# A change to a kernel

A Trainium2 kernel in raw Bass. Each change is traced through the code before it is run; then its result is given, and at the end why.

## The inputs

From the reference program:

~~~python
kernel_name = 'mk_xattn_ffn_d1_seqx_r8_a53ef8'
~~~

The reference program's inputs, by name, type and shape:

~~~text
x: float32 [16, 256, 128]
ctx_1024: float32 [16, 64, 128]
mask_BxS2_ik0: int32 [16, 64]
L0_xattn_Wq: float32 [128, 128]
L0_xattn_Wk: float32 [128, 128]
L0_xattn_Wv: float32 [128, 128]
L0_xattn_Wo: float32 [128, 128]
L0_ffn_gate_w: float32 [8, 128]
L0_ffn_wi_gate: float32 [8, 512, 128]
L0_ffn_wi_up: float32 [8, 512, 128]
L0_ffn_wo: float32 [8, 128, 512]
~~~

## The kernel

This version passes the check below. Parts that the changes do not touch are left out, as marked.

~~~python
from contextlib import ExitStack
import concourse.bass as bass
import numpy as np
from concourse import mybir
F32 = mybir.dt.float32
F32R = mybir.dt.float32r
BF16 = mybir.dt.bfloat16
I32 = mybir.dt.int32
U32 = mybir.dt.uint32
ALU = mybir.AluOpType
ACT = mybir.ActivationFunctionType
AX = mybir.AxisListType
P = 128
B, LQ, LK, D = 16, 256, 64, 128
HEADS, DPH = 16, 8
GROUPS, HG = 4, 4
TOKENS = B * LQ
TILES = TOKENS // P
E, F, TOPK = 8, 512, 2
CAP = int(TOKENS / E * 1.25)
ESLOTS = TOPK * CAP
SLOTS = E * ESLOTS
STILES = ESLOTS // P
ROW = 132
EPS = 1e-5
BIG = float(2.0 ** 127)
SCALE = DPH ** -0.5
ONE_ROW = 96
NROW = ONE_ROW + 1 + HEADS
FT = F // P
CHUNKS = [(0, 4), (4, 3), (7, 3)]
KBUF = 4
VROW = 2 * 144
BLOCKS = [(0, 3), (3, 4), (7, 3), (10, 2), (12, 1), (13, 1), (14, 1), (15, 1)]
ROUTED = {first + n + 2: m for m, (first, n) in enumerate(BLOCKS)}
POINTS = [(0,), (1,), (2,), (3,), (4,), (5,), (), (), (), (6, 7), (8, 9), (10, 11, 12, 13, 14, 15)]
DRAIN = [(), (0, 1, 2, 3, 4, 5), (), (), (6, 7, 8, 9, 10, 11, 12, 13, 14, 15), (), (), (), (), (), (), ()]
SENDS = {6: 2, 7: 2, 8: 1, 9: 1, 10: 3, 11: 3, 12: 2, 13: 3, 14: 3, 15: 3, 16: 3, 17: 2, 18: 2, 19: 2}
WARM = 36
PLACED = 16 * 4 * HG
C_IDENT = 0
C_KMASK = C_IDENT + P
C_VMASK = C_KMASK + GROUPS * HG
C_ORDER = C_VMASK + 2 * P
C_BASE = C_ORDER + E
C_LIMIT = C_BASE + TOPK * E
C_TRASH = C_LIMIT + TOPK
C_TOKEN = C_TRASH + TILES * TOPK
C_TRI = C_TOKEN + TILES
NCONST = C_TRI + P
# ... lines 51 to 76 left out
def program(nc, x, ctx, mask, wq, wk, wv, wo, gate, wgu, wdn, const, empty, zeros, out):
    slots = nc.dram_tensor("slots", [SLOTS + TOPK * TOKENS, ROW], F32, kind="Internal").ap()
    x_t = x.rearrange("(t p) d -> p t d", p=P)
    out_t = out[0:TOKENS, :].rearrange("(t p) d -> p t d", p=P)
    with ExitStack() as stack:
        def sb(name, shape, dt=F32, where=stack):
            return where.enter_context(nc.sbuf_tensor(name, shape, dt))
        def sem(name):
            return stack.enter_context(nc.semaphore(name))
        X = sb("X", [P, TILES, D])
        C = sb("C", [P, NCONST])
        W_RAW = [sb(f"w_raw{v}", [P, 2 * F + FT * D]) for v in range(2)]
        W_HI = [sb(f"w_hi{v}", [P, 2 * F], F32R) for v in range(2)]
        W_LO = [sb(f"w_lo{v}", [P, 2 * F], F32R) for v in range(2)]
        XL = [sb(f"xl{v}", [P, STILES, ROW]) for v in range(2)]
        IDX = [sb(f"idx{v}", [P, STILES], I32) for v in range(2)]
        part1 = ExitStack()
        def s1(name, shape, dt=F32):
            return sb(name, shape, dt, part1)
        TRI = s1("tri", [P, P], BF16)
        ONES = s1("ones", [P, P], BF16)
        CTX = s1("ctx", [P, B, LK])
        CTXM = s1("ctxm", [P, B, LK])
        CTX_HI = s1("ctx_hi", [P, B * LK], F32R)
        CTX_LO = s1("ctx_lo", [P, B * LK], F32R)
        MASKI = s1("maski", [P, B, LK], I32)
        MASKF = s1("maskf", [P, B, LK])
        ANY = s1("any", [P, B])
        NW = D + GROUPS * 96
        WQK = s1("wqk", [P, NW])
        WQK_HI = s1("wqk_hi", [P, NW], F32R)
        WQK_LO = s1("wqk_lo", [P, NW], F32R)
        SEL_HI = s1("sel_hi", [P, GROUPS, 3, 32], F32R)
        SEL_LO = s1("sel_lo", [P, GROUPS, 3, 32], F32R)
        WV = s1("wv", [P, D])
        WO = s1("wo", [P, D])
        GATE = s1("gate", [P, E])
        KC = s1("kc", [P, B, GROUPS, LK])
        V2 = s1("v2", [P, B, VROW])
        STATS = s1("stats", [P, TILES, 6])
        MV = s1("mv", [P, TILES, 2])
        VE = s1("ve", [P, TILES])
        RSTD = s1("rstd", [P, TILES])
        HALF = s1("half", [P, TILES])
        XN = [s1(f"xn{v}", [P, 2, D]) for v in range(2)]
        XT_HI = [s1(f"xt_hi{v}", [P, LQ], F32R) for v in range(2)]
        XT_LO = [s1(f"xt_lo{v}", [P, LQ], F32R) for v in range(2)]
        Q_HI = s1("q_hi", [P, LQ], F32R)
        Q_LO = s1("q_lo", [P, LQ], F32R)
        QS = [s1(f"qs{v}", [P, GROUPS, LQ], F32R) for v in range(2)]
        KS = s1("ks", [P, KBUF, GROUPS, HG * LK], F32R)
        MNEG = [s1(f"mneg{v}", [P, 2, 1 + HEADS]) for v in range(2)]
        PROBS = [s1(f"probs{v}", [P, GROUPS, 2, LQ]) for v in range(2)]
        LOGD = s1("logd", [P, LQ])
        GUESS = s1("guess", [P, LQ])
        ERR = s1("err", [P, LQ])
        RNEG = s1("rneg", [P, LQ])
        AT = s1("at", [P, LQ])
# ... lines 135 to 138 left out
        RALL = s1("rall", [P, TILES, ROW])
        X2T = [s1(f"x2t{v}", [P, LQ]) for v in range(2)]
        LOGIT = s1("logit", [P, TILES, E])
        R3 = s1("r3", [P, 8, TOPK * E])
        BEST = s1("best", [P, 8, 8])
        WHICH = s1("which", [P, 8, 8], U32)
        OH = s1("oh", [P, 8, TOPK, E], BF16)
        SEEN = s1("seen", [P, TOPK * E], BF16)
        ADDED = s1("added", [P, TOPK * E])
        DELTA = s1("delta", [P, 8])
        EXPD = s1("expd", [P, 8])
        DEN = s1("den", [P, 8])
        LIMIT = s1("limit", [P, 8, TOPK])
        PAST = s1("past", [P, 8, TOPK], I32)
        TRASH = s1("trash", [P, TILES, TOPK], I32)
        SLOT = s1("slot", [P, TILES, TOPK], I32)
        part1.close()
        part2 = ExitStack()
        def s2(name, shape, dt=F32):
            return sb(name, shape, dt, part2)
        EX_HI = [s2(f"ex_hi{v}", [P, ESLOTS], F32R) for v in range(2)]
        EX_LO = [s2(f"ex_lo{v}", [P, ESLOTS], F32R) for v in range(2)]
        SG = [s2(f"sg{v}", [P, 512]) for v in range(2)]
        H = [s2(f"h{v}", [P, FT, 512]) for v in range(2)]
        YS = [s2(f"ys{v}", [P, 4, D]) for v in range(2)]
        part2.close()
        BANK = [stack.enter_context(nc.psum_tensor(f"bank{i}", [P, 512], F32)) for i in range(8)]
        MX, ST, QP, DEN_PS, M0, M1 = BANK[0:2], BANK[2:4], BANK[4], BANK[5], BANK[6], BANK[7]
        OUT_PS = ST[1]
        K_PS = [MX[0], MX[1], QP, DEN_PS]
        GATE_PS, UP_PS, TB, Y_PS = BANK[0:2], BANK[2:4], BANK[4:6], BANK[6:8]
        const_in, mask_in, ctx_in, w_in = sem("const_in"), sem("mask_in"), sem("ctx_in"), sem("w_in")
# ... lines 171 to 173 left out
        raw_in = [sem(f"raw_in{v}") for v in range(2)]
# ... lines 175 to 198 left out
        w_hi_ready, w_ready = sem("w_hi_ready"), sem("w_ready")
        tb_full, ex_hi_ready, ex_ready, idx_ready = sem("tb_full"), sem("ex_hi_ready"), sem("ex_ready"), sem("idx_ready")
        g_full, u_full = sem("g_full"), sem("u_full")
        sg_ready, h_ready, dn_full, y_ready = sem("sg_ready"), sem("h_ready"), sem("dn_full"), sem("y_ready")
        returned = [sem(f"returned{v}") for v in range(2)]
        spare_in, stored = sem("spare_in"), sem("stored")
        IDENT = C[:, C_IDENT:C_IDENT + P]
        KMASK = C[:, C_KMASK:C_VMASK]
        VMASK = C[:, C_VMASK:C_ORDER].rearrange("p (s g c) -> p s g c", s=2, g=GROUPS)
        def over_batches(eng, step):
            for i in range(-1, B + 4):
                step(0, i)
        def ranks_of(m):
            return DEN_PS if BLOCKS[m][0] + BLOCKS[m][1] + 2 < B else MX[0]
        def has(it, off, ahead):
            return not isinstance(it, int) or 0 <= off + ahead < B
        def wait(eng, s, value):
            if not isinstance(value, int) or value > 0:
                eng.wait_ge(s, value)
        def held(eng, value):
            return value if isinstance(value, int) else eng.to_reg(value)
        def over_experts(eng, pair):
            pair(0, False)
            with eng.Fori(1, E // 2 - 1) as it:
                pair(it, False)
            pair(E // 2 - 1, True)
        RETURNS = [[sum(CHUNKS[m % 3][1] for m in range(n) if m % 2 == w) for w in range(2)] for n in range(7)]
        def first_rows(eng, c):
            t0, nt = CHUNKS[c]
            eng.dma_start(XL[0][:, t0:t0 + nt, :], slots[t0 * P:(t0 + nt) * P, :].rearrange("(t p) c -> p t c", p=P)).then_inc(xl_first[c], 16)
        def rows_loaded(eng, v, loads):
            if v == 0:
                wait(eng, xl_in[0], 16 * (loads - 1))
            else:
                eng.wait_ge(xl_in[1], 16 * loads)
        block = stack.enter_context(nc.Block())
        @block.sync
        def _(sp):
# ... lines 237 to 242 left out
            sp.dma_start(X[:, 0:8, :], x_t[:, 0:8, :]).then_inc(x_in[0], 16)
            sp.dma_start(C[:], const).then_inc(const_in, 16)
            sp.dma_start(WV[:], wv).then_inc(w_in, 16)
            for q in range(1, 4):
# ... lines 247 to 256 left out
            for v in range(2):
                sp.dma_start(W_RAW[v][:, 0:2 * F], wgu[v]).then_inc(raw_in[v], 16)
                sp.dma_start(W_RAW[v][:, 2 * F:], wdn[v]).then_inc(raw_in[v], 16)
            sp.wait_ge(k_used, 8)
            sp.wait_ge(ext_in, 64)
            def place_keys(j):
                b = slice(2 * j, 2 * j + 2)
                to = slice(2 * j % KBUF, 2 * j % KBUF + 2)
                done = keys_in[j % 2]
                sp.wait_ge(st_full, 4 * (2 * j - 2))
                for part in range(4):
                    for h in range(HG):
                        rows = slice(32 * part + DPH * h, 32 * part + DPH * h + DPH) if part < 3 else slice(ONE_ROW, ONE_ROW + 1)
                        sp.dma_start(KS[rows, to, :, h * LK:(h + 1) * LK].bitcast(F32), KC[rows, b, :, :]).then_inc(done, 16)
            def store_sums(i):
                sp.wait_ge(x1_ready, i + 1)
                sp.dma_start(out_t[:, 2 * i:2 * i + 2, :], X[:, 2 * i:2 * i + 2, :]).then_inc(stored, 16)
# ... lines 274 to 284 left out
            def pair(it, last):
                for v in range(2):
                    if last:
                        continue
                    sp.wait_ge(y_ready, 6 * it + 3 * v + 3)
                    e = 2 * it + (v + 2)
                    sp.dma_start(W_RAW[v][:, 0:2 * F], wgu[bass.ds(e, 1)].rearrange("a p f -> (a p) f")).then_inc(raw_in[v], 16)
                    sp.dma_start(W_RAW[v][:, 2 * F:], wdn[bass.ds(e, 1)].rearrange("a p f -> (a p) f")).then_inc(raw_in[v], 16)
                    sp.dma_start(XL[v][:], slots[bass.ds(e * ESLOTS, ESLOTS), :].rearrange("(t p) c -> p t c", p=P)
                                 ).then_inc(xl_in[v], 16)
            over_experts(sp, pair)
            sp.wait_ge(stored, 16 * B)
            sp.wait_ge(spare_in, 16)
            for w in range(2):
                sp.wait_ge(returned[w], 16 * 10 * (E // 2))
        @block.gpsimd
        def _(pool):
            nc.gpsimd.memset(KC[ONE_ROW:, :, :, :], 1.0).then_inc(pool_setup, 1)
            for v in range(2):
                ins = nc.gpsimd.memset(QS[v][ONE_ROW:ONE_ROW + 1, :, :].bitcast(F32), 1.0)
            ins.then_inc(pool_setup, 1)
            pool.wait_ge(pool_setup, 2)
            nc.gpsimd.memset(HALF[:], -0.5)
            nc.gpsimd.memset(ONES[:], 1.0)
            for v in range(2):
                nc.gpsimd.memset(MNEG[v][:], 1.0)
            nc.gpsimd.memset(RALL[:, :, D:ROW], 0.0)
            nc.gpsimd.memset(V2[:], 0.0).then_inc(v2_clear, 1)
            nc.gpsimd.memset(SEL_HI[:, :, 1, :].bitcast(F32), 0.0)
            nc.gpsimd.memset(SEL_LO[:].bitcast(F32), 0.0).then_inc(pool_setup, 1)
            pool.wait_ge(pool_setup, 3)
            pool.wait_ge(const_in, 16)
            ident_g = IDENT.rearrange("p (g c) -> p g c", g=GROUPS)
            for part, sel in ((0, SEL_HI), (2, SEL_HI), (1, SEL_LO)):
                ins = nc.gpsimd.tensor_copy(sel[:, :, part, :], ident_g)
            ins.then_inc(pool_setup, 1)
            nc.gpsimd.tensor_copy(TRI[:], C[:, C_TRI:C_TRI + P])
            nc.gpsimd.tensor_copy(SEEN[:], C[:, C_BASE:C_LIMIT])
            nc.gpsimd.tensor_copy(TRASH[:].rearrange("p t k -> p (t k)"), C[:, C_TRASH:C_TOKEN])
            nc.gpsimd.tensor_copy(RALL[:, :, D + 2], C[:, C_TOKEN:C_TOKEN + TILES]).then_inc(pool_setup, 1)
            def inverse_deviation(part, tiles):
                pool.wait_ge(ve_ready, part)
                nc.gpsimd.tensor_tensor(RSTD[:, tiles], VE[:, tiles], HALF[:, tiles], ALU.pow).then_inc(rstd_ready, 1)
            inverse_deviation(1, slice(0, 8))
            pool.wait_ge(const_in, 16)
            pool.wait_ge(k_used, 8)
            pool.wait_ge(ext_in, 64)
            def spread_keys(i):
                nc.gpsimd.tensor_tensor(
                    KS[0:NROW, i].rearrange("p g (h k) -> p g h k", h=HG),
                    KC[0:NROW, i].unsqueeze(2).to_broadcast([NROW, GROUPS, HG, LK]),
                    KMASK[0:NROW].rearrange("p (g h) -> p g h", g=GROUPS).unsqueeze(3).to_broadcast([NROW, GROUPS, HG, LK]),
                    ALU.mult).then_inc(ks_ready, 1)
            def inverse_deviation2(it, off):
                i, u = 2 * it + off, off % 2
                wait(pool, ve2_ready, i - 1)
                nc.gpsimd.tensor_tensor(RSTD2[u][:], VE2[u][:], HALF[:, 0:2], ALU.pow).then_inc(rstd2_ready, 1)
            def milestone(off, n):
                if off >= B:
                    return
                if n == 2:
                    pool.wait_ge(m_ready, 4 * off + 3)
                elif n == 3:
                    pool.wait_ge(at_ready, off)
                elif n == 4:
                    pool.wait_ge(x1_ready, off)
                elif n == 5 and off + 1 < B:
                    pool.wait_ge(m_ready, 4 * off + 5)
            def send(tile, off, n):
                for k in range(TOPK):
                    milestone(off, n + k)
                    nc.gpsimd.indirect_dma_start(
                        out=slots[:, :], out_offset=bass.IndirectOffsetOnAxis(ap=SLOT[:, tile, k:k + 1], axis=0),
                        in_=RALL[:, tile, :], in_offset=None).then_inc(sent[k], 16)
            def step(it, off):
                if has(it, off, -2):
# ... lines 361 to 367 left out
                for tile in range(first, first + SENDS.get(off, 0)):
                    if tile == 0:
                        pool.wait_ge(filled, 16 * E)
                    for m, (b0, n) in enumerate(BLOCKS):
                        if tile == 2 * b0:
                            pool.wait_ge(slot_ready, m + 1)
                    send(tile, off, TOPK * (tile - first))
            over_batches(pool, step)
            def split_weights(e, v, loads):
                loaded, used = held(pool, 32 * loads), held(pool, 12 * e - 12)
                pool.wait_ge(const_in, 16)
                pool.wait_ge(raw_in[v], loaded)
                wait(pool, u_full, used)
                nc.gpsimd.tensor_copy(W_HI[v][:], W_RAW[v][:, 0:2 * F]).then_inc(w_hi_ready, 1)
                pool.wait_ge(w_hi_ready, e + 1)
                nc.gpsimd.tensor_tensor(W_LO[v][:], W_RAW[v][:, 0:2 * F], W_HI[v][:].bitcast(F32), ALU.subtract
                                        ).then_inc(w_ready, 1)
            def pair(it, last):
                for v in range(2):
                    if not (last and v == 1) and not (isinstance(it, int) and it == 0 and v == 0):
                        split_weights(2 * it + (v + 1), 1 - v, it + (v + 1))
                    for w in range(2):
                        wait(pool, returned[w], 160 * it + 16 * RETURNS[3 * v][w])
                    for c, (t0, nt) in enumerate(CHUNKS):
                        n = 3 * v + c
                        rows = held(pool, 6 * it + (n + 1))
                        pool.wait_ge(stored, 16 * B)
                        pool.wait_ge(y_ready, rows)
                        for t in range(nt):
                            j = t0 + t
                            nc.gpsimd.indirect_dma_start(
                                out=out[:, :],
                                out_offset=bass.IndirectOffsetOnAxis(ap=IDX[v][:, j:j + 1], axis=0),
                                in_=YS[n % 2][:, t, :], in_offset=None, compute_op=ALU.add).then_inc(returned[n % 2], 16)
            pool.wait_ge(spare_in, 16)
            over_experts(pool, pair)
        @block.scalar
        def _(act):
            nc.scalar.preload_act_table_set("natural_log_exp_and_others")
            act.wait_ge(wqk_in, 32)
            nc.scalar.copy(WQK_HI[:], WQK[:]).then_inc(wsplit, 1)
            act.wait_ge(setup, 3)
            nc.scalar.copy(CTX_HI[:], CTXM[:].rearrange("p b k -> p (b k)")).then_inc(ctx_split, 1)
            for n in range(8):
                g, half = n // 2, n % 2
                act.wait_ge(k_full, n + 1)
                nc.scalar.copy(KC[0:96, 8 * half:8 * half + 8, g, :].bitcast(F32R),
                               K_PS[n % 4][0:96, :].rearrange("p (b k) -> p b k", k=LK)).then_inc(k_hi, 1)
            def exps(it, off, c, j):
                i = 2 * it + (off + c)
                act.wait_ge(st_full, 4 * i + (j + 1))
                if j == 0:
                    wait(act, pv_full, i - 1)
                nc.scalar.activation(PROBS[(off + c) % 2][:, j].rearrange("p s q -> p (s q)"), ST[j % 2][:], ACT.Exp
                                     ).then_inc(p_ready, 1)
            def weights_of(m):
                tiles = 2 * BLOCKS[m][1]
                act.wait_ge(delta_ready, m + 1)
                nc.scalar.activation(EXPD[:, 0:tiles], DELTA[:, 0:tiles], ACT.Exp).then_inc(expd_ready, 1)
            def keep_values(n):
                act.wait_ge(v_full, n + 1)
                act.wait_ge(v2_clear, 1)
                for half in range(2):
                    rows = slice(LK * half, LK * half + LK)
                    to = V2[rows, 4 * n:4 * n + 4].rearrange("p b (s x) -> p b s x", s=2)[:, :, :, DPH * half:DPH * half + D]
                    ins = nc.scalar.copy(to.rearrange("p b s (g c) -> p b s g c", g=GROUPS)[:, :, :, :, 0:DPH],
                                         ST[n % 2][rows, :].rearrange("p (b g s f e) -> p b s g f e", b=4, g=GROUPS, s=2, f=2)[:, :, :, :, half, :])
                ins.then_inc(v_used, 1)
            def stack_queries(it, off, h):
                i, u = 2 * it + off, off % 2
                act.wait_ge(sel_full, 2 * i + (3 + h))
                if h == 0:
                    wait(act, st_full, 4 * i)
                nc.scalar.copy(QS[1 - u][0:96, 2 * h:2 * h + 2, :].rearrange("p g q -> p (g q)"), QP[0:96, :]).then_inc(qs_ready, 1)
            def step(it, off):
# ... lines 443 to 466 left out
                if has(it, off, -2):
                    act.wait_ge(tx2_full, i - 1)
                    nc.scalar.copy(X2T[u][:], M1[:, 0:LQ]).then_inc(x2t_ready, 1)
                if has(it, off, -1):
                    act.wait_ge(logd_ready, i)
                    nc.scalar.activation(GUESS[:], LOGD[:], ACT.Exp, scale=-1.0).then_inc(guess_ready, 1)
                if has(it, off, 1):
# ... lines 474 to 476 left out
                if has(it, off, 0):
                    act.wait_ge(mt_full, i + 1)
                    nc.scalar.copy(QS[u][ONE_ROW:NROW, :, :],
                                   M0[0:1 + HEADS, 0:LQ].unsqueeze(1).to_broadcast([1 + HEADS, GROUPS, LQ])).then_inc(aug_ready, 1)
# ... lines 481 to 485 left out
                if off in (B + 1, B + 2):
                    v = off - B - 1
                    act.wait_ge(raw_in[v], 32)
                    nc.scalar.copy(W_HI[v][:], W_RAW[v][:, 0:2 * F]).then_inc(w_hi_ready, 1)
            over_batches(act, step)
            nc.scalar.preload_act_table_set("silu_and_others")
            for v in range(2):
                act.wait_ge(sent[v], 16 * TOPK * TILES // 2)
            first_rows(act, 1)
            def slots_hi(tn, v, chunks=(0, 1, 2)):
                for c in chunks:
                    t0, nt = CHUNKS[c]
                    act.wait_ge(tb_full, tn + (c + 1))
                    nc.scalar.copy(EX_HI[v][:, t0 * P:(t0 + nt) * P], TB[(3 * v + c) % 2][:, 0:nt * P]).then_inc(ex_hi_ready, 1)
            slots_hi(0, 0, (0, 1))
            def pair(it, last):
                for v in range(2):
                    for c, (t0, nt) in enumerate(CHUNKS):
                        for f in range(FT):
                            m = 12 * v + 4 * c + f
                            act.wait_ge(g_full, 24 * it + (m + 1))
                            wait(act, h_ready, 24 * it + (m - 1))
                            nc.scalar.activation(SG[m % 2][:, 0:nt * P], GATE_PS[m % 2][:, 0:nt * P], ACT.Silu).then_inc(sg_ready, 1)
                        if isinstance(it, int) and it == 0 and v == 0 and c == 0:
                            slots_hi(0, 0, (2,))
                    if not (last and v == 1):
                        slots_hi(6 * it + (3 * v + 3), 1 - v)
            over_experts(act, pair)
        @block.tensor
        def _(pe):
            def product3(ps, hi, lo, m_hi, m_lo):
                nc.tensor.matmul(ps, hi, m_hi, start=True, stop=False)
                nc.tensor.matmul(ps, lo, m_hi, start=False, stop=False)
                return nc.tensor.matmul(ps, hi, m_lo, start=False, stop=True)
# ... lines 520 to 546 left out
            def scores(it, off, c, j):
                i, u = 2 * it + (off + c), (off + c) % 2
                if j == 0:
                    pe.wait_ge(aug_ready, i + 1)
                wait(pe, p_ready, 4 * i + (j - 1))
                if isinstance(it, int) and i == 0 and j < 2:
                    pe.wait_ge(v_used, 4)
                for s in range(2):
                    mm = nc.tensor.matmul(ST[j % 2][:, s * LQ:(s + 1) * LQ], KS[0:NROW, i % KBUF, j, s * P:(s + 1) * P],
                                          QS[u][0:NROW, j, :], start=True, stop=True)
                mm.then_inc(st_full, 1)
            def select(it, off, h):
                i = 2 * it + off
                if h == 0:
                    pe.wait_ge(qlo_ready, i + 2)
                wait(pe, qs_ready, 2 * i + (2 + h))
                for gg in range(2):
                    g = 2 * h + gg
                    ps = QP[0:96, gg * LQ:(gg + 1) * LQ]
                    nc.tensor.matmul(ps, SEL_HI[:, g].rearrange("p a c -> p (a c)"), Q_HI[:], start=True, stop=False)
                    mm = nc.tensor.matmul(ps, SEL_LO[:, g].rearrange("p a c -> p (a c)"), Q_LO[:], start=False, stop=True)
                mm.then_inc(sel_full, 1)
            def project_values(n):
                pe.wait_ge(w_in, 48)
                if n >= 2:
                    pe.wait_ge(v_used, n - 1)
                for b in range(4):
                    for copy in range(2):
                        mm = nc.tensor.matmul(ST[n % 2][copy * LK:(copy + 1) * LK, b * D:(b + 1) * D], CTX[:, 4 * n + b, :], WV[:],
                                              start=True, stop=True)
                mm.then_inc(v_full, 1)
            def values(it, off, what):
                i, v = off, (off + 1) % 2
                for s in range(2):
                    for g in range(GROUPS):
                        w = V2[:, i - 1, s * D + 32 * g:s * D + 32 * g + 32] if what == 0 else VMASK[:, s, g, :]
                        mm = nc.tensor.matmul((OUT_PS, DEN_PS)[what][32 * g:32 * g + 32, 0:LQ], w,
                                              PROBS[v][:, g, s, :], start=(s == 0), stop=(s == 1))
                return mm
# ... lines 586 to 597 left out
            def step(it, off):
# ... lines 599 to 646 left out
                if has(it, off, 0):
                    pe.wait_ge(m_ready, 4 * i + 4)
                    for t in range(2):
                        mm = nc.tensor.transpose(M0[0:1 + HEADS, t * P:(t + 1) * P], MNEG[u][:, t, :], IDENT)
                    mm.then_inc(mt_full, 1)
                if has(it, off, -2):
                    pe.wait_ge(x2t_ready, i - 1)
                    for t in range(2):
                        mm = nc.tensor.matmul(M1[:, t * E:(t + 1) * E], X2T[u][:, t * P:(t + 1) * P], GATE[:], start=True, stop=True)
                    mm.then_inc(lg_full, 1)
                if has(it, off, 1):
                    select(it, off, 1)
                if has(it, off, -1):
# ... lines 660 to 662 left out
                    for t in range(2):
                        mm = nc.tensor.matmul(M1[:, t * D:(t + 1) * D], AT[:, t * P:(t + 1) * P], WO[:], start=True, stop=True)
                    mm.then_inc(wo_full, 1)
                if off in ROUTED and off < B:
                    rank(ROUTED[off])
# ... lines 668 to 671 left out
            def turn_slots(tn, loads, v, chunks):
                if loads is not None:
                    rows_loaded(pe, v, loads)
                for c in chunks:
                    t0, nt = CHUNKS[c]
                    if loads is None:
                        pe.wait_ge(xl_first[c], 16)
                    wait(pe, ex_ready, tn + (c - 1))
                    for t in range(nt):
                        mm = nc.tensor.transpose(TB[(3 * v + c) % 2][:, t * P:(t + 1) * P], XL[v][:, t0 + t, 0:D], IDENT)
                    mm.then_inc(tb_full, 1)
            def down(it, n, v, nt):
                pe.wait_ge(h_ready, 24 * it + 4 * (n + 1))
                if n >= 2 or not isinstance(it, int):
                    wait(pe, y_ready, 6 * it + (n - 1))
                for t in range(nt):
                    for f in range(FT):
                        mm = nc.tensor.matmul(Y_PS[n % 2][:, t * D:(t + 1) * D], H[n % 2][:, f, t * P:(t + 1) * P],
                                              W_RAW[v][:, 2 * F + f * D:2 * F + (f + 1) * D], start=(f == 0), stop=(f == FT - 1))
                mm.then_inc(dn_full, 1)
            pe.wait_ge(w_hi_ready, 1)
            for n in range(WARM):
                nc.tensor.matmul(GATE_PS[1][:], W_HI[0][:, 0:P], W_HI[0][:, 0:512], start=True, stop=True)
            turn_slots(0, None, 0, (0, 1))
            def pair(it, last):
                for v in range(2):
                    pe.wait_ge(w_ready, 2 * it + (v + 1))
                    for c, (t0, nt) in enumerate(CHUNKS):
                        n = 3 * v + c
                        pe.wait_ge(ex_ready, 6 * it + (n + 1))
                        cols = slice(t0 * P, (t0 + nt) * P)
                        for f in range(FT):
                            m = 4 * n + f
                            for ps, w0, read, full in ((GATE_PS, 0, sg_ready, g_full), (UP_PS, F, h_ready, u_full)):
                                wait(pe, read, 24 * it + (m - 1))
                                w = slice(w0 + f * P, w0 + (f + 1) * P)
                                mm = product3(ps[m % 2][:, 0:nt * P], W_HI[v][:, w], W_LO[v][:, w], EX_HI[v][:, cols], EX_LO[v][:, cols])
                                mm.then_inc(full, 1)
                            if f == 1 and c > 0:
                                down(it, n - 1, v, CHUNKS[c - 1][1])
                        if isinstance(it, int) and it == 0 and v == 0 and c == 0:
                            turn_slots(0, None, 0, (2,))
                    if not (last and v == 1):
                        turn_slots(6 * it + (3 * v + 3), it + (v + 1), 1 - v, (0, 1))
                    down(it, 3 * v + 2, v, CHUNKS[2][1])
                    if not (last and v == 1):
                        turn_slots(6 * it + (3 * v + 3), it + (v + 1), 1 - v, (2,))
            over_experts(pe, pair)
        @block.vector
        def _(dve):
# ... lines 722 to 727 left out
            any_b = ANY[:].unsqueeze(2).to_broadcast([P, B, LK])
            nc.vector.tensor_tensor(CTXM[:], CTX[:], any_b, ALU.mult).then_inc(setup, 1)
            dve.wait_ge(wsplit, 1)
            nc.vector.tensor_tensor(WQK_LO[:], WQK[:], WQK_HI[:].bitcast(F32), ALU.subtract).then_inc(wsplit, 1)
            dve.wait_ge(ctx_split, 1)
            nc.vector.tensor_tensor(CTX_LO[:], CTXM[:].rearrange("p b k -> p (b k)"), CTX_HI[:].bitcast(F32), ALU.subtract
                                    ).then_inc(ctx_split, 1)
            nc.vector.tensor_scalar(MASKF[:], MASKF[:], -1.0, BIG, ALU.add, ALU.mult).then_inc(setup, 1)
            dve.wait_ge(setup, 4)
            nc.vector.tensor_tensor(MASKF[:], MASKF[:], any_b, ALU.mult).then_inc(setup, 1)
            def statistics(first, last):
                for t in range(first, last):
                    if t % 8 == 0:
                        dve.wait_ge(x_in[t // 8], 16)
                    ins = nc.vector.bn_stats(STATS[:, t, :], X[:, t, :])
                return ins
            def mean_and_variance(first, last, steps):
                dve.wait_ge(setup, steps)
                for t in range(first, last):
                    ins = nc.vector.bn_aggr(MV[:, t, :], STATS[:, t, :])
                ins.then_inc(setup, 1)
                dve.wait_ge(setup, steps + 1)
                nc.vector.tensor_scalar(VE[:, first:last], MV[:, first:last, 1], EPS, None, ALU.add).then_inc(ve_ready, 1)
# ... lines 751 to 758 left out
            def norm(i, v):
                dve.wait_ge(rstd_ready, i // 4 + 1 if isinstance(i, int) else 4)
                wait(dve, tx_full, i - 1)
                xv, mv, rstd = X[:, bass.ds(2 * i, 2), :], MV[:, bass.ds(2 * i, 2), :], RSTD[:, bass.ds(2 * i, 2)]
                for t in range(2):
                    ins = nc.vector.tensor_scalar(XN[v][:, t, :], xv[:, t, :], mv[:, t, 0:1], rstd[:, t:t + 1], ALU.subtract, ALU.mult)
                ins.then_inc(xn_ready, 1)
            norm(0, 0)
            def row_max(it, off, m):
                i, u = 2 * it + off, off % 2
                t, b = m // 2, m % 2
                dve.wait_ge(mx_full, 4 * i + (m + 1))
                if m == 0:
                    wait(dve, mt_full, i - 1)
                nc.vector.tensor_reduce(MNEG[u][:, t, 1 + 8 * b:9 + 8 * b], MX[b][:].rearrange("p (h k) -> p h k", k=LK),
                                        AX.X, ALU.max, negate=True).then_inc(m_ready, 1)
            def link(m, done):
                dve.wait_ge(route_step, ROUTE * m + done)
            ROUTE = 10
# ... lines 778 to 834 left out
            def routing(i, point):
                if i not in ROUTED:
                    return
                for part in (POINTS if i < B else DRAIN)[point]:
                    if part < 6:
                        choose(ROUTED[i], part)
                    else:
                        place(ROUTED[i], part - 6)
            def step(it, off):
# ... lines 844 to 911 left out
                if has(it, off, -1):
                    dve.wait_ge(wo_full, i)
                    xv = X[:, bass.ds(2 * i - 2, 2), :]
                    nc.vector.tensor_tensor(xv, M1[:, 0:2 * D].rearrange("p (t d) -> p t d", t=2), xv, ALU.add).then_inc(x1_ready, 1)
                if has(it, off, -1):
                    there = held(dve, i)
                    dve.wait_ge(x_in[3], 16)
                    dve.wait_ge(x1_ready, there)
                    for t in range(2):
                        ins = nc.vector.bn_stats(STATS2[1 - u][:, t, :], xv[:, t, :])
                    ins.then_inc(ln2_step, 1)
                routing(i, 11)
                if isinstance(it, int) and -1 <= off < 2:
# ... lines 925 to 927 left out
            over_batches(dve, step)
            def slots_lo(tn, v, chunks=(0, 1, 2)):
                for c in chunks:
                    t0, nt = CHUNKS[c]
                    cols = slice(t0 * P, (t0 + nt) * P)
                    dve.wait_ge(ex_hi_ready, tn + (c + 1))
                    nc.vector.tensor_tensor(EX_LO[v][:, cols], TB[(3 * v + c) % 2][:, 0:nt * P], EX_HI[v][:, cols].bitcast(F32),
                                            ALU.subtract).then_inc(ex_ready, 1)
            def tokens_of(v, loads):
                if loads is None:
                    for c in range(3):
                        dve.wait_ge(xl_first[c], 16)
                else:
                    rows_loaded(dve, v, loads)
                nc.vector.tensor_copy(IDX[v][:], XL[v][:, :, D + 2]).then_inc(idx_ready, 1)
            def weigh(it, n, v):
                t0, nt = CHUNKS[n % 3]
                dve.wait_ge(dn_full, 6 * it + (n + 1))
                wait(dve, returned[n % 2], 160 * it + 16 * RETURNS[n][n % 2])
                for t in range(nt):
                    k = (t0 + t) * P // CAP
                    ins = nc.vector.tensor_scalar(YS[n % 2][:, t, :], Y_PS[n % 2][:, t * D:(t + 1) * D],
                                                  XL[v][:, t0 + t, D + k:D + k + 1], None, ALU.mult)
                ins.then_inc(y_ready, 1)
            slots_lo(0, 0, (0, 1))
            def pair(it, last):
                for v in range(2):
                    for c, (t0, nt) in enumerate(CHUNKS):
                        n = 3 * v + c
                        for f in range(FT):
                            m = 4 * n + f
                            dve.wait_ge(sg_ready, 24 * it + (m + 1))
                            dve.wait_ge(u_full, 24 * it + (m + 1))
                            if f == 0:
                                wait(dve, dn_full, 6 * it + (n - 1))
                            nc.vector.tensor_tensor(H[n % 2][:, f, 0:nt * P], SG[m % 2][:, 0:nt * P], UP_PS[m % 2][:, 0:nt * P],
                                                    ALU.mult).then_inc(h_ready, 1)
                            if f == 2 and c > 0:
                                weigh(it, n - 1, v)
                        if isinstance(it, int) and it == 0 and v == 0 and c == 0:
                            slots_lo(0, 0, (2,))
                            tokens_of(0, None)
                    if not (last and v == 1):
                        slots_lo(6 * it + (3 * v + 3), 1 - v)
                    weigh(it, 3 * v + 2, v)
                    if not (last and v == 1):
                        for w in range(2):
                            wait(dve, returned[w], 160 * it + 16 * RETURNS[3 * v][w])
                        tokens_of(1 - v, it + (v + 1))
            over_experts(dve, pair)
def kernel(**inputs):
    import concourse.bacc as bacc
    from concourse.bass_utils import run_bass_kernel_spmd
    a = {k: np.asarray(v) for k, v in inputs.items()}
    const, empty, zeros = constants()
    def stacked(w):
        g = w.reshape(D, GROUPS, 1, 32)
        return np.ascontiguousarray(np.broadcast_to(g, (D, GROUPS, 3, 32)).reshape(D, GROUPS * 96))
    wg, wu, wd = (a["L0_ffn_" + n] for n in ("wi_gate", "wi_up", "wo"))
    arrays = {
        "x": np.ascontiguousarray(a["x"].reshape(TOKENS, D)),
        "ctx": np.ascontiguousarray(a["ctx_1024"].transpose(2, 0, 1)),
        "mask": np.ascontiguousarray(a["mask_BxS2_ik0"]),
        "wq": a["L0_xattn_Wq"],
        "wk": stacked(a["L0_xattn_Wk"]),
        "wv": a["L0_xattn_Wv"],
        "wo": a["L0_xattn_Wo"],
        "gate": np.ascontiguousarray(a["L0_ffn_gate_w"].T),
        "wgu": np.ascontiguousarray(np.concatenate([wg.transpose(0, 2, 1), wu.transpose(0, 2, 1)], axis=2)),
        "wdn": np.ascontiguousarray(wd.transpose(0, 2, 1).reshape(E, FT, P, D).transpose(0, 2, 1, 3).reshape(E, P, FT * D)),
        "const": const,
        "empty": empty,
        "zeros": zeros,
    }
    nc = bacc.Bacc("TRN2", target_bir_lowering=False, num_devices=1)
    args = [nc.dram_tensor(f"in_{n}", v.shape, mybir.dt.from_np(v.dtype), kind="ExternalInput").ap() for n, v in arrays.items()]
    args.append(nc.dram_tensor("out", (TOKENS + ESLOTS, D), F32, kind="ExternalOutput").ap())
    program(nc, *args)
    r = run_bass_kernel_spmd(nc, [{f"in_{n}": v for n, v in arrays.items()}], core_ids=[0])
    return r.results[0]["out"][0:TOKENS].reshape(B, LQ, D)
~~~

## The check

Each version is built for the chip and then run in the instruction-level simulator with its race detector on. The run must end, and the outputs must be finite and agree with the reference within bounds. A version can fail by a data race, a semaphore race, a deadlock, NaN or inf, wrong values, a read of memory that it has not written, or a refusal by the build. The simulator fills memory that was never written with NaN and refuses most reads of bytes that still belong to an earlier tile.

## Change 1, to the kernel above

~~~diff
--- before.py
+++ after.py
@@ -28,7 +28,8 @@
 ONE_ROW = 96
 NROW = ONE_ROW + 1 + HEADS
 FT = F // P
-CHUNKS = [(0, 4), (4, 3), (7, 3)]
+LOADS = [(0, 2), (2, 4), (6, 4)]
+NC = STILES // 2
 KBUF = 4
 VROW = 2 * 144
 BLOCKS = [(0, 3), (3, 4), (7, 3), (10, 2), (12, 1), (13, 1), (14, 1), (15, 1)]
@@ -158,9 +159,9 @@
             return sb(name, shape, dt, part2)
         EX_HI = [s2(f"ex_hi{v}", [P, ESLOTS], F32R) for v in range(2)]
         EX_LO = [s2(f"ex_lo{v}", [P, ESLOTS], F32R) for v in range(2)]
-        SG = [s2(f"sg{v}", [P, 512]) for v in range(2)]
-        H = [s2(f"h{v}", [P, FT, 512]) for v in range(2)]
-        YS = [s2(f"ys{v}", [P, 4, D]) for v in range(2)]
+        SG = [s2(f"sg{v}", [P, 2 * P]) for v in range(2)]
+        H = [s2(f"h{v}", [P, FT, 2 * P]) for v in range(2)]
+        YS = [s2(f"ys{c}", [P, 2, D]) for c in range(NC)]
         part2.close()
         BANK = [stack.enter_context(nc.psum_tensor(f"bank{i}", [P, 512], F32)) for i in range(8)]
         MX, ST, QP, DEN_PS, M0, M1 = BANK[0:2], BANK[2:4], BANK[4], BANK[5], BANK[6], BANK[7]
@@ -200,7 +201,7 @@
         tb_full, ex_hi_ready, ex_ready, idx_ready = sem("tb_full"), sem("ex_hi_ready"), sem("ex_ready"), sem("idx_ready")
         g_full, u_full = sem("g_full"), sem("u_full")
         sg_ready, h_ready, dn_full, y_ready = sem("sg_ready"), sem("h_ready"), sem("dn_full"), sem("y_ready")
-        returned = [sem(f"returned{v}") for v in range(2)]
+        returned = [sem(f"returned{c}") for c in range(NC)]
         spare_in, stored = sem("spare_in"), sem("stored")
         IDENT = C[:, C_IDENT:C_IDENT + P]
         KMASK = C[:, C_KMASK:C_VMASK]
@@ -222,9 +223,10 @@
             with eng.Fori(1, E // 2 - 1) as it:
                 pair(it, False)
             pair(E // 2 - 1, True)
-        RETURNS = [[sum(CHUNKS[m % 3][1] for m in range(n) if m % 2 == w) for w in range(2)] for n in range(7)]
+        def turned(c):
+            return 1 if c == 0 else 2 if c < 3 else 3
         def first_rows(eng, c):
-            t0, nt = CHUNKS[c]
+            t0, nt = LOADS[c]
             eng.dma_start(XL[0][:, t0:t0 + nt, :], slots[t0 * P:(t0 + nt) * P, :].rearrange("(t p) c -> p t c", p=P)).then_inc(xl_first[c], 16)
         def rows_loaded(eng, v, loads):
             if v == 0:
@@ -286,7 +288,7 @@
                 for v in range(2):
                     if last:
                         continue
-                    sp.wait_ge(y_ready, 6 * it + 3 * v + 3)
+                    sp.wait_ge(y_ready, 2 * NC * it + NC * v + NC)
                     e = 2 * it + (v + 2)
                     sp.dma_start(W_RAW[v][:, 0:2 * F], wgu[bass.ds(e, 1)].rearrange("a p f -> (a p) f")).then_inc(raw_in[v], 16)
                     sp.dma_start(W_RAW[v][:, 2 * F:], wdn[bass.ds(e, 1)].rearrange("a p f -> (a p) f")).then_inc(raw_in[v], 16)
@@ -295,8 +297,8 @@
             over_experts(sp, pair)
             sp.wait_ge(stored, 16 * B)
             sp.wait_ge(spare_in, 16)
-            for w in range(2):
-                sp.wait_ge(returned[w], 16 * 10 * (E // 2))
+            for c in range(NC):
+                sp.wait_ge(returned[c], 32 * E)
         @block.gpsimd
         def _(pool):
             nc.gpsimd.memset(KC[ONE_ROW:, :, :, :], 1.0).then_inc(pool_setup, 1)
@@ -373,32 +375,21 @@
                             pool.wait_ge(slot_ready, m + 1)
                     send(tile, off, TOPK * (tile - first))
             over_batches(pool, step)
-            def split_weights(e, v, loads):
-                loaded, used = held(pool, 32 * loads), held(pool, 12 * e - 12)
-                pool.wait_ge(const_in, 16)
-                pool.wait_ge(raw_in[v], loaded)
-                wait(pool, u_full, used)
-                nc.gpsimd.tensor_copy(W_HI[v][:], W_RAW[v][:, 0:2 * F]).then_inc(w_hi_ready, 1)
-                pool.wait_ge(w_hi_ready, e + 1)
-                nc.gpsimd.tensor_tensor(W_LO[v][:], W_RAW[v][:, 0:2 * F], W_HI[v][:].bitcast(F32), ALU.subtract
-                                        ).then_inc(w_ready, 1)
             def pair(it, last):
                 for v in range(2):
-                    if not (last and v == 1) and not (isinstance(it, int) and it == 0 and v == 0):
-                        split_weights(2 * it + (v + 1), 1 - v, it + (v + 1))
-                    for w in range(2):
-                        wait(pool, returned[w], 160 * it + 16 * RETURNS[3 * v][w])
-                    for c, (t0, nt) in enumerate(CHUNKS):
-                        n = 3 * v + c
-                        rows = held(pool, 6 * it + (n + 1))
+                    for c in range(NC):
+                        if c == 0:
+                            for w in range(NC):
+                                wait(pool, returned[w], 64 * it + 32 * v)
+                        rows = held(pool, 2 * NC * it + (NC * v + c + 1))
                         pool.wait_ge(stored, 16 * B)
                         pool.wait_ge(y_ready, rows)
-                        for t in range(nt):
-                            j = t0 + t
+                        for t in range(2):
+                            j = 2 * c + t
                             nc.gpsimd.indirect_dma_start(
                                 out=out[:, :],
                                 out_offset=bass.IndirectOffsetOnAxis(ap=IDX[v][:, j:j + 1], axis=0),
-                                in_=YS[n % 2][:, t, :], in_offset=None, compute_op=ALU.add).then_inc(returned[n % 2], 16)
+                                in_=YS[c][:, t, :], in_offset=None, compute_op=ALU.add).then_inc(returned[c], 16)
             pool.wait_ge(spare_in, 16)
             over_experts(pool, pair)
         @block.scalar
@@ -494,18 +485,27 @@
             first_rows(act, 1)
             def slots_hi(tn, v, chunks=(0, 1, 2)):
                 for c in chunks:
-                    t0, nt = CHUNKS[c]
+                    t0, nt = LOADS[c]
                     act.wait_ge(tb_full, tn + (c + 1))
                     nc.scalar.copy(EX_HI[v][:, t0 * P:(t0 + nt) * P], TB[(3 * v + c) % 2][:, 0:nt * P]).then_inc(ex_hi_ready, 1)
             slots_hi(0, 0, (0, 1))
+            def weights_hi(v, part, loads):
+                cols = slice(F // 2 * part, F // 2 * part + F // 2)
+                loaded = held(act, 32 * loads)
+                act.wait_ge(raw_in[v], loaded)
+                nc.scalar.copy(W_HI[v][:, cols], W_RAW[v][:, cols]).then_inc(w_hi_ready, 1)
             def pair(it, last):
                 for v in range(2):
-                    for c, (t0, nt) in enumerate(CHUNKS):
+                    split = not (last and v == 1) and not (isinstance(it, int) and it == 0 and v == 0)
+                    for c in range(NC):
                         for f in range(FT):
-                            m = 12 * v + 4 * c + f
-                            act.wait_ge(g_full, 24 * it + (m + 1))
-                            wait(act, h_ready, 24 * it + (m - 1))
-                            nc.scalar.activation(SG[m % 2][:, 0:nt * P], GATE_PS[m % 2][:, 0:nt * P], ACT.Silu).then_inc(sg_ready, 1)
+                            n = NC * v + c
+                            m = FT * n + f
+                            act.wait_ge(g_full, 2 * NC * FT * it + (m + 1))
+                            wait(act, h_ready, 2 * NC * FT * it + (m - 1))
+                            nc.scalar.activation(SG[m % 2][:], GATE_PS[m % 2][:, 0:2 * P], ACT.Silu).then_inc(sg_ready, 1)
+                            if split and c in (2, 3) and f in (1, 2):
+                                weights_hi(1 - v, 2 * (c - 2) + f - 1, it + (v + 1))
                         if isinstance(it, int) and it == 0 and v == 0 and c == 0:
                             slots_hi(0, 0, (2,))
                     if not (last and v == 1):
@@ -673,18 +673,18 @@
                 if loads is not None:
                     rows_loaded(pe, v, loads)
                 for c in chunks:
-                    t0, nt = CHUNKS[c]
+                    t0, nt = LOADS[c]
                     if loads is None:
                         pe.wait_ge(xl_first[c], 16)
                     wait(pe, ex_ready, tn + (c - 1))
                     for t in range(nt):
                         mm = nc.tensor.transpose(TB[(3 * v + c) % 2][:, t * P:(t + 1) * P], XL[v][:, t0 + t, 0:D], IDENT)
                     mm.then_inc(tb_full, 1)
-            def down(it, n, v, nt):
-                pe.wait_ge(h_ready, 24 * it + 4 * (n + 1))
+            def down(it, n, v):
+                pe.wait_ge(h_ready, 2 * NC * FT * it + FT * (n + 1))
                 if n >= 2 or not isinstance(it, int):
-                    wait(pe, y_ready, 6 * it + (n - 1))
-                for t in range(nt):
+                    wait(pe, y_ready, 2 * NC * it + (n - 1))
+                for t in range(2):
                     for f in range(FT):
                         mm = nc.tensor.matmul(Y_PS[n % 2][:, t * D:(t + 1) * D], H[n % 2][:, f, t * P:(t + 1) * P],
                                               W_RAW[v][:, 2 * F + f * D:2 * F + (f + 1) * D], start=(f == 0), stop=(f == FT - 1))
@@ -696,24 +696,24 @@
             def pair(it, last):
                 for v in range(2):
                     pe.wait_ge(w_ready, 2 * it + (v + 1))
-                    for c, (t0, nt) in enumerate(CHUNKS):
-                        n = 3 * v + c
-                        pe.wait_ge(ex_ready, 6 * it + (n + 1))
-                        cols = slice(t0 * P, (t0 + nt) * P)
+                    for c in range(NC):
+                        n = NC * v + c
+                        pe.wait_ge(ex_ready, 6 * it + (3 * v + turned(c)))
+                        cols = slice(2 * c * P, (2 * c + 2) * P)
                         for f in range(FT):
-                            m = 4 * n + f
+                            m = FT * n + f
                             for ps, w0, read, full in ((GATE_PS, 0, sg_ready, g_full), (UP_PS, F, h_ready, u_full)):
-                                wait(pe, read, 24 * it + (m - 1))
+                                wait(pe, read, 2 * NC * FT * it + (m - 1))
                                 w = slice(w0 + f * P, w0 + (f + 1) * P)
-                                mm = product3(ps[m % 2][:, 0:nt * P], W_HI[v][:, w], W_LO[v][:, w], EX_HI[v][:, cols], EX_LO[v][:, cols])
+                                mm = product3(ps[m % 2][:, 0:2 * P], W_HI[v][:, w], W_LO[v][:, w], EX_HI[v][:, cols], EX_LO[v][:, cols])
                                 mm.then_inc(full, 1)
                             if f == 1 and c > 0:
-                                down(it, n - 1, v, CHUNKS[c - 1][1])
+                                down(it, n - 1, v)
                         if isinstance(it, int) and it == 0 and v == 0 and c == 0:
                             turn_slots(0, None, 0, (2,))
                     if not (last and v == 1):
                         turn_slots(6 * it + (3 * v + 3), it + (v + 1), 1 - v, (0, 1))
-                    down(it, 3 * v + 2, v, CHUNKS[2][1])
+                    down(it, NC * v + NC - 1, v)
                     if not (last and v == 1):
                         turn_slots(6 * it + (3 * v + 3), it + (v + 1), 1 - v, (2,))
             over_experts(pe, pair)
@@ -928,7 +928,7 @@
             over_batches(dve, step)
             def slots_lo(tn, v, chunks=(0, 1, 2)):
                 for c in chunks:
-                    t0, nt = CHUNKS[c]
+                    t0, nt = LOADS[c]
                     cols = slice(t0 * P, (t0 + nt) * P)
                     dve.wait_ge(ex_hi_ready, tn + (c + 1))
                     nc.vector.tensor_tensor(EX_LO[v][:, cols], TB[(3 * v + c) % 2][:, 0:nt * P], EX_HI[v][:, cols].bitcast(F32),
@@ -941,27 +941,37 @@
                     rows_loaded(dve, v, loads)
                 nc.vector.tensor_copy(IDX[v][:], XL[v][:, :, D + 2]).then_inc(idx_ready, 1)
             def weigh(it, n, v):
-                t0, nt = CHUNKS[n % 3]
-                dve.wait_ge(dn_full, 6 * it + (n + 1))
-                wait(dve, returned[n % 2], 160 * it + 16 * RETURNS[n][n % 2])
-                for t in range(nt):
+                c, t0 = n % NC, 2 * (n % NC)
+                dve.wait_ge(dn_full, 2 * NC * it + (n + 1))
+                wait(dve, returned[c], 64 * it + 32 * v)
+                for t in range(2):
                     k = (t0 + t) * P // CAP
-                    ins = nc.vector.tensor_scalar(YS[n % 2][:, t, :], Y_PS[n % 2][:, t * D:(t + 1) * D],
+                    ins = nc.vector.tensor_scalar(YS[c][:, t, :], Y_PS[n % 2][:, t * D:(t + 1) * D],
                                                   XL[v][:, t0 + t, D + k:D + k + 1], None, ALU.mult)
                 ins.then_inc(y_ready, 1)
             slots_lo(0, 0, (0, 1))
+            def weights_lo(v, part, e):
+                cols = slice(F // 2 * part, F // 2 * part + F // 2)
+                split = held(dve, 4 * e - 5 + part)
+                dve.wait_ge(w_hi_ready, split)
+                ins = nc.vector.tensor_tensor(W_LO[v][:, cols], W_RAW[v][:, cols], W_HI[v][:, cols].bitcast(F32), ALU.subtract)
+                if part == 3:
+                    ins.then_inc(w_ready, 1)
             def pair(it, last):
                 for v in range(2):
-                    for c, (t0, nt) in enumerate(CHUNKS):
-                        n = 3 * v + c
+                    split = not (last and v == 1) and not (isinstance(it, int) and it == 0 and v == 0)
+                    for c in range(NC):
+                        n = NC * v + c
                         for f in range(FT):
-                            m = 4 * n + f
-                            dve.wait_ge(sg_ready, 24 * it + (m + 1))
-                            dve.wait_ge(u_full, 24 * it + (m + 1))
+                            m = FT * n + f
+                            dve.wait_ge(sg_ready, 2 * NC * FT * it + (m + 1))
+                            dve.wait_ge(u_full, 2 * NC * FT * it + (m + 1))
                             if f == 0:
-                                wait(dve, dn_full, 6 * it + (n - 1))
-                            nc.vector.tensor_tensor(H[n % 2][:, f, 0:nt * P], SG[m % 2][:, 0:nt * P], UP_PS[m % 2][:, 0:nt * P],
-                                                    ALU.mult).then_inc(h_ready, 1)
+                                wait(dve, dn_full, 2 * NC * it + (n - 1))
+                            nc.vector.tensor_tensor(H[n % 2][:, f, :], SG[m % 2][:], UP_PS[m % 2][:, 0:2 * P], ALU.mult).then_inc(h_ready, 1)
+                            if f == 1 and split and c >= 3:
+                                weights_lo(1 - v, 2 * c - 6, 2 * it + (v + 1))
+                                weights_lo(1 - v, 2 * c - 5, 2 * it + (v + 1))
                             if f == 2 and c > 0:
                                 weigh(it, n - 1, v)
                         if isinstance(it, int) and it == 0 and v == 0 and c == 0:
@@ -969,10 +979,10 @@
                             tokens_of(0, None)
                     if not (last and v == 1):
                         slots_lo(6 * it + (3 * v + 3), 1 - v)
-                    weigh(it, 3 * v + 2, v)
+                    weigh(it, NC * v + NC - 1, v)
                     if not (last and v == 1):
-                        for w in range(2):
-                            wait(dve, returned[w], 160 * it + 16 * RETURNS[3 * v][w])
+                        for c in range(NC):
+                            wait(dve, returned[c], 64 * it + 32 * v)
                         tokens_of(1 - v, it + (v + 1))
             over_experts(dve, pair)
 def kernel(**inputs):
~~~

### Trace

1. The diff, in order.
 - Constants: `CHUNKS` goes; `LOADS` and `NC` arrive.
 - Part 2 buffers: `SG`, `H` shrink to 256 columns; `YS` becomes five `[P, 2, D]` tiles.
 - `returned` becomes five semaphores; `RETURNS` gives way to `turned`; `first_rows` uses `LOADS`.
 - Sync: new `y_ready` count and new final waits.
 - Pool: `split_weights` removed; scatter loop in five chunks.
 - Scalar: `slots_hi` on `LOADS`, new `weights_hi`, new Silu counts.
 - Tensor: `turn_slots`, `down` and the gate/up counts, banks 0 to 7.
 - Vector: `slots_lo`, `weigh`, new `weights_lo`, new `H` counts, `tokens_of` waits.

2. Shapes. `CAP` = 640, `ESLOTS` = 1280, `STILES` = 10, so `NC` = 5. `LOADS` covers tiles 0-1, 2-5, 6-9. Chunks 0, 1-2 and 3-4 need loads 1, 2 and 3, exactly what `turned` returns. The largest transpose load fills 4·128 = 512 columns, one bank.

3. Does the first load need different send waits now? k=0 slots are tiles 0-4, k=1 slots tiles 5-9. Load 0 stays wholly in k=0, load 2 wholly in k=1, load 1 mixed as before, and scalar waits for both `sent` before `first_rows(act, 1)`. The issuers of loads 0 and 2 are left out; either kind of wait would still fit.

4. Part 2 overlays part 1. `EX_*` keep bytes 0-20480. `SG` is now 20480-22528, `H` 22528-30720, `YS` 30720-35840. Part 1 there holds `MASKI` tail, `MASKF`, `ANY`, `WQK*`, `SEL_*`, `WV`, `WO`, `GATE` and the first 416 bytes of `KC`. Can `YS` overwrite a live `WO` or `GATE`? `weigh` waits on `dn_full`, posted by a matmul after all part 1 matmuls; the Trainium skill (TensorE) states matmuls complete in program order. `SEL_*` are written by Pool before `pool_setup` and read by the tensor engine. `KC` readers feed keys that the scores consumed first. Total space falls: `SG`+`H`+`YS` was 24576 bytes, now 15360.

5. Gate/up counts. Per pair there are 2·5·4 = 40 products. m = 4n+f, n = 5v+c, m from 0 to 39. Both 40 and 10 are even, so `m % 2` and `n % 2` carry across pairs. `GATE_PS` waits `sg_ready` ≥ 40it+m-1, so product m-2 was read; `UP_PS` waits `h_ready` likewise; `SG` waits `h_ready` ≥ 40it+m-1. Each is the two-deep bound.

6. `H` and `Y_PS`. Vector at f=0 waits `dn_full` ≥ 10it+n-1, meaning `down(n-2)` is finished: n=5 wants 4, n=6 wants 5, posted at the end of v=0. `down` waits `y_ready` ≥ 10it+n-1. In the last pair n=0 and 1 skip that wait since `it` is an int. Could `Y_PS[0]` be unread then? `down(3, 0)` waits `h_ready` ≥ 124, and vector writes that `H` only after `weigh` of n=9 in pair 2. The order comes through vector's program order; n=1 follows the same way.

7. Weight halves. `2*F` = 1024, `F // 2` = 256, parts 0-3 tile it. Scalar: c=2, f=1,2 gives parts 0,1; c=3 gives 2,3. Vector: c=3 gives 0,1; c=4 gives 2,3. `w_hi_ready` starts at 2 (off B+1 and B+2), then four per expert from e=2. Part p of e is increment 2+4(e-2)+p+1 = 4e-5+p. For e=2: 3 to 6; e=5: 15 to 18; e=7: 23 to 26. `w_ready` gains one per expert at part 3, and the tensor engine asks e+1. The initial two `w_ready` posts are left out, untouched.

8. Removed Pool waits: `const_in`, `raw_in[v]`, `u_full`, and its self-wait. `raw_in` moves to scalar with 32·loads: it=0, v=1 asks `raw_in[0]` ≥ 64; it=1, v=0 asks `raw_in[1]` ≥ 64; it=3, v=0 asks 128. Both loads of the expert are counted, so the `W_RAW` down part is landed too, and the chain to the tensor engine is `w_hi_ready`, then `w_ready`. Is the old `u_full` guard lost? Scalar writes `W_HI[1-v]` after `g_full` of expert k chunk 2; every matmul of expert k-1 precedes it. Vector writes `W_LO[1-v]` after `u_full` of expert k chunk 3, which protects it as well.

9. Reload of `W_RAW[v]`: sync waits `y_ready` ≥ 10it+5v+5. Vector posts that after its own `weights_lo` of that expert, which waited on scalar, and after `dn_full` of its last chunk. All readers are finished; `XL[v]` readers likewise.

10. Can scalar block forever on `raw_in` inside expert k? The load needs `y_ready` = 5k, whose last `weigh` follows `slots_lo` for expert k. That needs `slots_hi`, which scalar does before expert k, and the transpose of load 2, after `down(5v'+4)`. That `down` needs `y_ready` up to its n-1, given by `weigh` at c=3. No edge returns to scalar's blocked instruction. Vector at c=3 needs parts issued at c=2; at c=4, parts issued at c=3, so that wait ends too.

11. Scatters. Each `returned[c]` gains 32 per expert, so 32k = 64it+32v before expert k. Pool waits for all five at c=0 before any accumulate of expert k; this matters because the Trainium skill (DMA) says overlapping accumulates lose additions. Within one expert a token comes once if its two choices differ; the routing and constants are left out. Sync ends on 32·8 = 256.

12. `YS[c]` reuse: `weigh` waits `returned[c]` ≥ 32k, covering expert k-1. `IDX[1-v]` is rewritten after all five reach 32k, covering expert k-1, its last reader. Could expert k increments satisfy a 32k wait early? They are issued only after Pool has seen 32k on every semaphore, so the partial-count hazard between DMAs is absent.

13. `ex_ready` in slots: expert k needs 3k+`turned(c)`. At start `slots_lo(0, 0, (0, 1))` gives 2, enough for chunks 0-2; load 2 is turned after chunk 0, before chunk 3 asks 3. `TB` parity stays 3v+c.

14. New operands: scalar copy and vector subtract on SBUF with fp32 and F32R views, as in the initial split and the `WQK_LO` lines. `held` is now used on scalar and vector, with an ordinary multiply and add as on Pool. Three more semaphores are small beside the 256 on the core, of which some are reserved, though the full total cannot be formed.

15. Weighing: the riskiest new access is scalar's write of `W_HI[1-v]` without `u_full`; the line `act.wait_ge(g_full, 2 * NC * FT * it + (m + 1))` orders it after expert k-1. No printed line shows a fault. Left-out uses of `CHUNKS` or a register limit remain the residual risk. Forecast: a pass.

Verdict before the run: it passes the check (chance of passing: 87 in 100).

### Result

The version passed the check. It also gave the right result on a Trainium2 chip.

## Why change 1 passed

A near version failed with a data race:

~~~text
RaceCondition: Single-core race (core 0)
READ(out) without proper synchronization with prior op WRITE(out) that updates returned4 to 32, but this READ only waited on returned4 >= 0. Both are SDMA packets (numbered per (queue, engine) ring, over the whole run, in the order their producers registered them): prior is packet #73 on SWDGE queue 0 (qPoolDynamic) engine 0; current is packet #75 on SWDGE queue 0 (qPoolDynamic) engine 0: same ring (engine 0), but no packet from #73 up to (not including) #75 carries DMB, and a bit on the later packet itself orders nothing before it. Remedy: DMB on the earlier packet (or one between them) if th [cut]
[cut]
~~~

From that version to this one (the hunks that bear on the fault; 6 others are left out):

~~~diff
--- before.py
+++ after.py
@@ -225,8 +224,4 @@
                 pair(it, False)
             pair(E // 2 - 1, True)
-        def loads_of(v):
-            return LOADS_BACK if v else LOADS
-        def tile_of(v, c):
-            return STILES - 2 * c - 2 if v else 2 * c
         def turned(c):
             return 1 if c == 0 else 2 if c < 3 else 3
@@ -385,8 +380,5 @@
                     for c in range(NC):
                         if c == 0:
-                            for w in range(3):
-                                wait(pool, returned[w], 64 * it + 32 * v)
-                        if c == 2:
-                            for w in range(3, NC):
+                            for w in range(NC):
                                 wait(pool, returned[w], 64 * it + 32 * v)
                         rows = held(pool, 2 * NC * it + (NC * v + c + 1))
@@ -394,5 +386,5 @@
                         pool.wait_ge(y_ready, rows)
                         for t in range(2):
-                            j = tile_of(v, c) + t
+                            j = 2 * c + t
                             nc.gpsimd.indirect_dma_start(
                                 out=out[:, :],
~~~

The easiest place to break is the boundary between two experts. Every scatter uses `compute_op=ALU.add` on `out`, and one token can sit in two experts' slots. The DMA page of the Trainium skill says an accumulate reads its destination and writes it later, that nothing holds the bytes in between, and that one queue or engine does not order a DMA's read after an earlier DMA's write.

Before expert k's first scatter, Pool runs `for w in range(NC):` with `wait(pool, returned[w], 64 * it + 32 * v)`. Each `returned[c]` gains two increments of 16 per expert, so that value is 32k: all of expert k-1 has landed.

The near version waited at `c == 0` only for `range(3)`, and left `range(3, NC)` to `c == 2`. The second increment of chunk 4 in expert 0 brings `returned4` to 32. The reported read had waited only for 0, so it likely belongs to expert 1's chunk 0 or 1. The message adds that the packets share a ring with no DMB between them.

That version's `tile_of` walked odd experts backwards, so adjacent chunks of two experts held the same choice k. The aim was likely disjoint tokens. The checker still found the pair unordered. Whether real token rows or spare rows overlapped rests on left-out lines, and harm on a chip was not run.

The trace in hindsight. The forecast was right. Step 11 decided it: it takes all five waits at c=0 as the order between experts' accumulates, which is exactly what the near version weakened. Step 15 named another access, the write of `W_HI[1-v]`, as riskiest.

Step 14 is false in "`held` is now used on scalar and vector": vector already had `there = held(dve, i)`, so only scalar's use can be new, and parts of scalar's earlier code are left out.

Recounted and correct: 35840 bytes to the end of `YS`, 416 bytes into `KC`, 40 products a pair, 3 to 6 and 23 to 26 on `w_hi_ready`, and 256 at the end. Step 3 rested on left-out issuers of loads 0 and 2, and step 11 on left-out routing. The pass settles the doubts about leftover `CHUNKS` uses and registers for this build.

To carry over. When accumulating scatters are split over more completion semaphores, a sure order is that every semaphore of the earlier group is waited for at its full count before the first scatter that may touch the same rows. Waits placed a few chunks later do not cover the scatters already issued.
